# A change to a kernel

A Trainium2 kernel in raw Bass. Each change is traced through the code before it is run; then its result is given, and at the end why.

## The inputs

From the reference program:

~~~python
kernel_name = 'mk_seq_postln_d1_jaxref_r8_88e634'
~~~

The reference program's inputs, by name, type and shape:

~~~text
L0_attn_hidden_states: float32 [4, 512, 256]
L0_attn_Wq: float32 [256, 256]
L0_attn_Wk: float32 [256, 256]
L0_attn_Wv: float32 [256, 256]
L0_attn_Wb: float32 [256, 8]
L0_attn_conv_q: float32 [256, 4]
L0_attn_conv_k: float32 [256, 4]
L0_attn_conv_v: float32 [256, 4]
L0_attn_norm_w: float32 [32]
L0_attn_Wo: float32 [256, 256]
L0_ffn_Wr: float32 [256, 8]
L0_ffn_Wg: float32 [8, 256, 176]
L0_ffn_Wu: float32 [8, 256, 176]
L0_ffn_Wd: float32 [8, 176, 256]
~~~

## The kernel

This version passes the check below. Parts that the changes do not touch are left out, as marked.

~~~python
from contextlib import ExitStack
import concourse.bass as bass
from concourse import mybir
F32 = mybir.dt.float32
F32R = mybir.dt.float32r
I32 = mybir.dt.int32
ALU = mybir.AluOpType
ACT = mybir.ActivationFunctionType
AX = mybir.AxisListType
P = 128
B, T, D = 4, 512, 256
H, DH, TAPS = 8, 32, 4
HG, HL = 2, 4
C = 32
NC = T // C
G = HG * NC
KT = D // P
TT = T // P
E, I, TOP = 8, 176, 2
F = E * I
FT = F // P
BANK = 512
L2_EPS, RMS_EPS, LN_EPS = 1e-6, 1e-5, 1e-5
MAGIC = float(0x5F3759DF)
HT_CHUNKS = [(0, 4), (4, 8), (8, FT)]
NHT = len(HT_CHUNKS)
STEPS = TT * E + 4
DVE_PREPARE, DVE_MIX, DVE_EXPERTS = 28, 117, 25
def wide(ap):
    return ap.bitcast(F32)
def blocks(ap):
    return ap.rearrange("p (g i) -> p g i", i=C)
def along(ap, n):
    return ap.unsqueeze(2).broadcast_to((ap.shape[0], ap.shape[1], n))
def build(nc, x, wq, wk, wv, wb, cq, ck, cv, norm_w, wo, wr, wg, wu, wd, out):
    ctx = ExitStack()
    FIRST, LAST = 0, B - 1
    def sb(name, shape, dt=F32):
        return ctx.enter_context(nc.sbuf_tensor(name, shape, dt))
    def sem(name):
        return ctx.enter_context(nc.semaphore(name))
    with ctx:
# ... lines 43 to 47 left out
        wd_hi, wd_lo = (sb(f"wd_{s}", [P, FT, D], F32R) for s in ("hi", "lo"))
        taps = sb("taps", [P, 3, HG, TAPS])
        norm_col = sb("norm_col", [P, 1])
        wr_raw = sb("wr_raw", [P, KT, E])
        wb_raw = sb("wb_raw", [P, KT, E])
        ident = sb("ident", [P, P])
        eye = sb("eye", [P, C])
        causal = sb("causal", [P, C])
        before = sb("before", [P, E, E])
        xT_hi, xT_lo = (sb(f"xT_{s}", [P, KT, T], F32R) for s in ("hi", "lo"))
        y = sb("y", [P, 3, HG * T])
        tok = sb("tok", [P, 3, G * C])
        big = sb("big", [P, 2 * G * C])
        bd1 = sb("bd1", [P, G, HL, C])
        bd2 = sb("bd2", [P, G, HL, C])
        zb = sb("zb", [P, G * C])
        R = sb("R", [P, G, 2 * C])
        A = sb("A", [P, C * C])
        X = sb("X", [P, C * C])
# ... lines 67 to 71 left out
        x2 = sb("x2", [P, TT, D])
        stats, mv = sb("stats", [P, TT, 6]), sb("mv", [P, TT, 2])
        x2T_hi, x2T_lo = (sb(f"x2T_{s}", [P, KT, T], F32R) for s in ("hi", "lo"))
        lg, pr = sb("lg", [P, TT, E]), sb("pr", [P, TT, E])
        rank, cw = sb("rank", [P, TT, E]), sb("cw", [P, TT, E])
        row = sb("row", [P, 4, TT])
        sg = sb("sg", [P, 2, I])
        h = sb("h", [P, F])
        hT_hi, hT_lo = (sb(f"hT_{s}", [P, 2, 4, P], F32R) for s in ("hi", "lo"))
# ... lines 81 to 87 left out
        kn, TTr, Mx, QeT = (tok[:, 0, :] for _ in range(4))
        qn, Qe = (tok[:, 1, :] for _ in range(2))
        knf, pt = (tok[:, 2, :] for _ in range(2))
        Mt, otok, of = (zb[:] for _ in range(3))
        Y = zb[:, 0:256]
        pair, tie = (zb[:, j * TT * E * E:(j + 1) * TT * E * E].rearrange("p (t e f) -> p t e f", t=TT, e=E) for j in range(2))
        rhs1 = big[:].rearrange("p (g n) -> p g n", n=2 * C)
        prod = big[:]
        Nst, PU = (big[:, j * G * C:(j + 1) * G * C].rearrange("p (g n) -> p g n", n=C) for j in range(2))
        on, sqo = big[:, 0:G * C], big[:, G * C:2 * G * C]
        x1 = big[:, 0:TT * D].rearrange("p (t n) -> p t n", t=TT)
        WU = R
        S = A[:].rearrange("p (r c n) -> p r c n", r=HG, c=NC)
        of_hi, of_lo = (w[:].rearrange("p k t -> p (k t)") for w in (xT_hi, xT_lo))
        yout = x2
        wb_wide = A[:, 0:KT * P].rearrange("p (k n) -> p k n", k=KT)
        def pieces():
            for e in range(E):
                yield gu_hi[:, :, e, :], gu_lo[:, :, e, :], (wg[e], wu[e]), KT
            for f in range(0, FT, 2):
                n = min(2, FT - f)
                yield wd_hi[:, f:f + n, :], wd_lo[:, f:f + n, :], wd.rearrange("e i n -> (e i) n")[f * P:(f + n) * P, :], n
        PIECES = list(pieces())
        slots = [h[:, k * KT * 2 * I:(k + 1) * KT * 2 * I] for k in range(2)]
        def slot(j):
            hi = PIECES[j][0]
            n = hi.shape[1] * hi.shape[2]
            return slots[j % 2][:, 0:n].rearrange("p (t n) -> p t n", t=hi.shape[1])
        def loaded(j):
            return 16 * sum(2 if i < E else 1 for i in range(j % 2, j + 1, 2))
        BETWEEN = [range(0, 2), range(2, 6), range(6, 10), range(10, 14)]
        def earlier(b, k):
            return not isinstance(b, int) or b >= k
        TRANSPOSE_AT = {4: (0, 0), 7: (0, 1), 1: (1, 2)}
        DOWN_AT = {5: (0, 0), 0: (1, 1), 2: (1, 2)}
        def due(table, n):
            t, e = divmod(n, E)
            if e in table and 0 <= t - table[e][0] < TT:
                return t - table[e][0], table[e][1]
            return None
        pa = ctx.enter_context(nc.psum_tensor("pa", [P, 4, BANK], F32))
        pg = [ctx.enter_context(nc.psum_tensor(f"pg{i}", [P, BANK], F32)) for i in range(2)]
        ph = ctx.enter_context(nc.psum_tensor("ph", [P, BANK], F32))
        py = ctx.enter_context(nc.psum_tensor("py", [P, BANK], F32))
        paf = pa[:].rearrange("p r n -> p (r n)")
        pa64 = paf.rearrange("p (g n) -> p g n", n=2 * C)
        names = """ld_x ld_res ld_small ld_w ld_slot0 ld_slot1 st_out
            const_ok split_ok stage_free zero_ok
            xT_ready xT_hi_done xT_lo_done proj_ready tap_done proj_free th_done silu_done tok_done
            sq_done rs_done norm_done bdKt_done knf_done rhs1_done bdK_done mm1_done pt_done A_done
            bdP_done inv_done mul_done TT_done bdT_done mm2_done wu_done mm4_done m_done n_done
            mm3_done qe_done pu_done mt_done bdM_done qet_done bdQe_done s_done rec_done o_ready
            otok_done sqo_done ro_done on_done of_done of_hi_done of_lo_done wo_ready x1_done pm_done down_done x2_done
            x2T_ready x2T_hi_done x2T_lo_done lg_ready lm_done exp_done cw_done
            gu_ready silu2_done h_done hT_ready hT_hi_done hT_lo_done y1_done out_ok
            dve_p dve_a dve_m pool_a""".split()
        s = {n: sem(n) for n in names}
        def steps(step, first, last):
            if step:
                for n in range(first, last):
                    step(n)
# ... lines 149 to 152 left out
            def load_x(b):
                if b is not FIRST:
                    sp.wait_ge(s["rs_done"], b)
                sp.dma_start(xin[:], x[bass.ds(b, 1), :, :].rearrange("o (t p) n -> p (o t) n", p=P)).then_inc(s["ld_x"], 16)
            def load_res(b):
                if b is not LAST:
                    sp.wait_ge(s["tok_done"], 3 * (b + 2))
                else:
                    sp.wait_ge(s["x1_done"], b)
                sp.dma_start(xres[:], x[bass.ds(b, 1), :, :].rearrange("o (t p) n -> p (o t) n", p=P)).then_inc(s["ld_res"], 16)
            def store(b):
                sp.wait_ge(s["out_ok"], (b + 1))
                sp.dma_start(out[bass.ds(b, 1), :, :].rearrange("o (t p) n -> p (o t) n", p=P), yout[:]).then_inc(s["st_out"], 16)
# ... lines 166 to 199 left out
        def _(pe):
            def three(dst, a_hi, a_lo, b_hi, b_lo, first, last):
                pe.matmul(dst, a_hi, b_hi, start=first, stop=False)
                pe.matmul(dst, a_hi, b_lo, start=False, stop=False)
                return pe.matmul(dst, a_lo, b_hi, start=False, stop=last)
            def x_transposes(b):
                pe.wait_ge(s["ld_x"], 16 * (b + 1))
                if b is not FIRST:
                    pe.wait_ge(s["proj_free"], 7 * b)
                if earlier(b, 2):
                    pe.wait_ge(s["cw_done"], b - 1)
                for k in range(KT):
                    for t in range(TT):
                        last = pe.transpose(pa[:, k, t * P:(t + 1) * P], xin[:, t, k * P:(k + 1) * P], ident[:])
                    last.then_inc(s["xT_ready"], 1)
# ... lines 215 to 228 left out
            def gram(b):
                if b is not LAST:
                    pe.wait_ge(s["proj_free"], 7 * (b + 2))
                else:
                    pe.wait_ge(s["cw_done"], b)
                pe.wait_ge(s["rhs1_done"], b + 1)
                pe.wait_ge(s["bdK_done"], b + 1)
                for g in range(G):
                    last = pe.matmul(pa64[:, g, :], bd1[:, g, :, :].rearrange("p h i -> p (h i)"), rhs1[:, g, :], start=True, stop=True)
                last.then_inc(s["mm1_done"], 1)
            def solve(b):
                pe.wait_ge(s["norm_done"], 4 * (b + 1))
                pe.wait_ge(s["A_done"], b + 1)
                pe.wait_ge(s["pt_done"], b + 1)
                pe.wait_ge(s["bdT_done"], b + 1)
                for r in range(4):
                    for g in range(8 * r, 8 * r + 8):
                        last = pe.matmul(pa64[:, g, :], bd1[:, g, :, :].rearrange("p h i -> p (h i)"), R[:, g, :], start=True, stop=True)
                    last.then_inc(s["mm2_done"], 1)
                pe.wait_ge(s["bdKt_done"], b + 1)
                for r in range(4):
                    pe.wait_ge(s["wu_done"], 4 * b + r + 1)
                    for g in range(8 * r, 8 * r + 8):
                        last = pe.matmul(pa64[:, g, :], bd2[:, g, :, :].rearrange("p h i -> p (h i)"), WU[:, g, :], start=True, stop=True)
                    last.then_inc(s["mm4_done"], 1)
                pe.wait_ge(s["bdP_done"], b + 1)
                for r in range(4):
                    pe.wait_ge(s["m_done"], 4 * b + r + 1)
                    pe.wait_ge(s["n_done"], 4 * b + r + 1)
                    for g in range(8 * r, 8 * r + 8):
                        last = pe.matmul(pa64[:, g, :], bd2[:, g, :, :].rearrange("p h i -> p (h i)"), WU[:, g, :], start=True, stop=True)
                    last.then_inc(s["mm3_done"], 1)
            def recurrence(b, step):
                pe.wait_ge(s["qe_done"], 4 * (b + 1))
                pe.wait_ge(s["pu_done"], 4 * (b + 1))
                pe.wait_ge(s["bdM_done"], b + 1)
                for c in range(1, NC - 1):
                    pe.wait_ge(s["s_done"], (NC - 1) * b + c)
                    for hg in range(HG):
                        at = (c % 2) * HG * C + hg * C
                        last = pe.matmul(pa[:, 0, at:at + C], bd1[:, hg * NC + c, :, :].rearrange("p h i -> p (h i)"), S[:, hg, c, :], start=True, stop=True)
                    last.then_inc(s["rec_done"], 1)
                    step(c)
            def outputs(b):
                pe.wait_ge(s["bdQe_done"], b + 1)
                pe.wait_ge(s["s_done"], (NC - 1) * (b + 1))
                for hg in range(HG):
                    for c in range(NC):
                        last = pe.matmul(pa[:, 2 + hg, c * C:(c + 1) * C], bd2[:, hg * NC + c, :, :].rearrange("p h i -> p (h i)"), S[:, hg, c, :], start=True, stop=True)
                    last.then_inc(s["o_ready"], 1)
            def out_projection(b):
                pe.wait_ge(s["otok_done"], HG * (b + 1))
                pe.wait_ge(s["of_lo_done"], b + 1)
                for t in range(TT):
                    for hg in range(HG):
                        at = hg * T + t * P
                        last = three(pa[:, t, 0:D], of_hi[:, at:at + P], of_lo[:, at:at + P], wo_hi[:, hg, :], wo_lo[:, hg, :], hg == 0, hg == HG - 1)
                    last.then_inc(s["wo_ready"], 1)
            def router(b):
                pe.wait_ge(s["x2_done"], b + 1)
                for k in range(KT):
                    for t in range(TT):
                        last = pe.transpose(pa[:, k, t * P:(t + 1) * P], x2[:, t, k * P:(k + 1) * P], ident[:])
                    last.then_inc(s["x2T_ready"], 1)
                pe.wait_ge(s["x2T_lo_done"], KT * (b + 1))
                for t in range(TT):
                    for k in range(KT):
                        a, c = (w[:, k, t * P:(t + 1) * P] for w in (x2T_hi, x2T_lo))
                        last = three(pa[:, 2, t * E:(t + 1) * E], a, c, wr_hi[:, k, :], wr_lo[:, k, :], k == 0, k == KT - 1)
                last.then_inc(s["lg_ready"], 1)
            def transposes(m, t, j):
                f0, f1 = HT_CHUNKS[j]
                if t or j:
                    pe.wait_ge(s["hT_lo_done"], NHT * (TT * m + t) + j)
                pe.wait_ge(s["h_done"], TT * E * m + t * E + (f1 * P - 1) // I + 1)
                for f in range(f0, f1):
                    last = pe.transpose(ph[:, (f - f0) * P:(f - f0 + 1) * P], h[:, f * P:(f + 1) * P], ident[:])
                last.then_inc(s["hT_ready"], 1)
            def down(m, t, j):
                if j == 0 and t:
                    pe.wait_ge(s["y1_done"], TT * m + t)
                pe.wait_ge(s["hT_lo_done"], NHT * (TT * m + t) + j + 1)
                at = (NHT * t + j) % 2
                f0, f1 = HT_CHUNKS[j]
                for f in range(f0, f1):
                    last = three(py[:, 0:D], hT_hi[:, at, f - f0, :], hT_lo[:, at, f - f0, :], wd_hi[:, f, :], wd_lo[:, f, :], f == 0, f == FT - 1)
                last.then_inc(s["down_done"], 1)
# ... lines 316 to 328 left out
            def body(b, prepares, step):
                if prepares:
                    x_transposes(b + 1)
                    projections(b + 1)
                steps(step, 0, 2)
                gram(b)
                steps(step, 2, 18)
                solve(b)
                recurrence(b, lambda c: steps(step, 17 + c, 18 + c) if c < 11 else None)
                outputs(b)
                steps(step, 28, STEPS)
                out_projection(b)
                router(b)
# ... lines 342 to 353 left out
        def _(act):
            def spread(dst, src, done):
                for q in range(HL):
                    rows = slice(q * C, q * C + C)
                    last = act.activation(dst[rows, :, q, :], blocks(src[rows]), ACT.Copy)
                last.then_inc(done, 1)
            def x_split(b):
                if earlier(b, 2):
                    act.wait_ge(s["wo_ready"], TT * (b - 1))
                for k in range(KT):
                    act.wait_ge(s["xT_ready"], KT * b + k + 1)
                    act.activation(xT_hi[:, k, :], pa[:, k, :], ACT.Copy).then_inc(s["xT_hi_done"], 1)
            def taps_and_silu(b):
                act.wait_ge(s["proj_free"], 7 * b + 1)
                act.activation(blocks_of_beta(th), btr.rearrange("p (c r) -> p r c", r=C)[:, 0:HG, :], ACT.Tanh, scale=0.5).then_inc(s["th_done"], 1)
                for j in range(3):
                    for hg in range(HG):
                        n = HG * j + hg
                        act.wait_ge(s["proj_ready"], 7 * b + n + 2)
                        act.activation(y[:, j, hg * T:(hg + 1) * T], pa[:, (n + 3) % 4, :], ACT.Copy,
                                       scale=taps[:, j, hg, TAPS - 1:TAPS]).then_inc(s["tap_done"], 1)
                    if j:
                        silu(b, j - 1)
                silu(b, 2)
            def squares(b):
                for j in range(2):
                    act.wait_ge(s["tok_done"], 3 * b + j + 1)
                    act.activation(sq[:, j * 1024:(j + 1) * 1024], tok[:, j, :], ACT.Square).then_inc(s["sq_done"], 1)
            def silu(b, j):
                act.wait_ge(s["proj_free"], 7 * b + 1 + HG * (j + 1))
                act.activation(y[:, j, :], y[:, j, :], ACT.Silu).then_inc(s["silu_done"], 1)
            def spread_k(b):
                act.wait_ge(s["knf_done"], b + 1)
                spread(bd1, knf, s["bdK_done"])
            def spread_k_tokens(b):
                act.wait_ge(s["norm_done"], 4 * b + 1)
                spread(bd2, kn, s["bdKt_done"])
            def take_p(b):
                act.wait_ge(s["A_done"], b + 1)
                act.activation(blocks(pt), pa64[:, :, C:2 * C], ACT.Copy).then_inc(s["pt_done"], 1)
            def take_solved(b):
                act.wait_ge(s["TT_done"], b + 1)
                spread(bd1, TTr, s["bdT_done"])
                for r in range(4):
                    act.wait_ge(s["mm2_done"], 4 * b + r + 1)
                    act.activation(WU[:, 8 * r:8 * r + 8, :], pa64[:, 8 * r:8 * r + 8, :], ACT.Copy).then_inc(s["wu_done"], 1)
                for r in range(4):
                    act.wait_ge(s["m_done"], 4 * b + r + 1)
                    act.activation(Nst[:, 8 * r:8 * r + 8, :], pa64[:, 8 * r:8 * r + 8, C:2 * C], ACT.Copy).then_inc(s["n_done"], 1)
                act.wait_ge(s["mm4_done"], 4 * (b + 1))
                act.wait_ge(s["pm_done"], b + 1)
                spread(bd2, pt, s["bdP_done"])
                act.wait_ge(s["mt_done"], b + 1)
                spread(bd1, Mt, s["bdM_done"])
                for r in range(4):
                    act.wait_ge(s["qe_done"], 4 * b + r + 1)
                    act.activation(PU[:, 8 * r:8 * r + 8, :], pa64[:, 8 * r:8 * r + 8, C:2 * C], ACT.Copy).then_inc(s["pu_done"], 1)
                act.wait_ge(s["qet_done"], b + 1)
                spread(bd2, QeT, s["bdQe_done"])
            def normalise_o(b):
                act.wait_ge(s["otok_done"], HG * (b + 1))
                act.activation(sqo, otok, ACT.Square).then_inc(s["sqo_done"], 1)
            def take_of(b):
                act.wait_ge(s["of_done"], b + 1)
                act.activation(of_hi, of, ACT.Copy).then_inc(s["of_hi_done"], 1)
            def x2_split(b):
                if b is not FIRST:
                    act.wait_ge(s["gu_ready"], TT * E * b)
                for k in range(KT):
                    act.wait_ge(s["x2T_ready"], KT * b + k + 1)
                    act.activation(x2T_hi[:, k, :], pa[:, k, :], ACT.Copy).then_inc(s["x2T_hi_done"], 1)
                act.wait_ge(s["lm_done"], b + 1)
                act.activation(pr[:], lg[:], ACT.Exp).then_inc(s["exp_done"], 1)
# ... lines 427 to 441 left out
            def blocks_of_beta(ap):
                return ap[:].rearrange("p (r c) -> p r c", r=HG)
            act.wait_ge(s["zero_ok"], 1)
            def high_parts(part):
                for j in BETWEEN[part]:
                    act.wait_ge(s[f"ld_slot{j % 2}"], loaded(j))
                    act.activation(PIECES[j][0], slot(j), ACT.Copy).then_inc(s["mul_done"], 1)
            def body(b, prepares, step):
                if prepares:
                    x_split(b + 1)
                spread_k(b)
                if prepares:
                    taps_and_silu(b + 1)
                spread_k_tokens(b)
                steps(step, 0, 2)
                take_p(b)
                steps(step, 2, 18)
                if step is None:
                    high_parts(1)
                    high_parts(2)
                take_solved(b)
                steps(step, 18, 28)
                if prepares:
                    squares(b + 1)
                if step is None:
                    high_parts(3)
                normalise_o(b)
                steps(step, 28, STEPS)
                take_of(b)
                x2_split(b)
# ... lines 472 to 482 left out
        def _(pool):
            def normalise(b):
                k_rs, q_rs = rs[:, 0:G], rs[:, G:2 * G]
                pool.wait_ge(s["rs_done"], b + 1)
                pool.tensor_tensor(blocks(kn), blocks(tok[:, 0, :]), along(k_rs, C), ALU.mult).then_inc(s["norm_done"], 1)
                pool.wait_ge(s["norm_done"], 4 * b + 1)
                pool.tensor_tensor(R[:, :, 0:C], blocks(kn), along(nbeta[:], C), ALU.mult).then_inc(s["norm_done"], 1)
                pool.tensor_tensor(blocks(qn), blocks(tok[:, 1, :]), along(q_rs, C), ALU.mult).then_inc(s["norm_done"], 1)
                pool.wait_ge(s["tok_done"], 3 * (b + 1))
                pool.tensor_tensor(R[:, :, C:2 * C], blocks(tok[:, 2, :]), along(beta[:], C), ALU.mult).then_inc(s["norm_done"], 1)
            def mask_p(b):
                pool.wait_ge(s["pt_done"], b + 1)
                pool.tensor_tensor(blocks(pt), blocks(pt), causal[:].unsqueeze(1).broadcast_to((P, G, C)), ALU.mult).then_inc(s["pm_done"], 1)
            def normalise_o(b):
                pool.wait_ge(s["ro_done"], b + 1)
                pool.tensor_tensor(blocks(on), blocks(otok), along(ro[:], C), ALU.mult).then_inc(s["on_done"], 1)
                pool.wait_ge(s["of_hi_done"], b + 1)
                pool.tensor_tensor(of_lo, of, wide(of_hi), ALU.subtract).then_inc(s["of_lo_done"], 1)
            own = [0]
            def settled(ins):
                own[0] += 1
                ins.then_inc(s["pool_a"], 1)
                pool.wait_ge(s["pool_a"], own[0])
# ... lines 506 to 511 left out
            settled(pool.memset(before[:], 1.0))
            pool.affine_select(out=before[:], in_=before[:], compare_op=ALU.is_gt, fill=0.0, base=0, pattern=[[1, E], [-1, E]], channel_multiplier=0).then_inc(s["const_ok"], 1)
            def low_parts(part):
                for j in BETWEEN[part]:
                    pool.wait_ge(s["mul_done"], j + 1)
                    pool.tensor_tensor(PIECES[j][1], slot(j), wide(PIECES[j][0]), ALU.subtract).then_inc(s["stage_free"], 1)
            def body(b, prepares, first=False):
                mask_p(b)
                if first:
                    low_parts(1)
                    low_parts(2)
                    low_parts(3)
                normalise_o(b)
                if prepares:
                    normalise(b + 1)
# ... lines 527 to 533 left out
        def _(dve):
            class Own:
                def __init__(self, semaphore, per_batch):
                    self.sem, self.per, self.n, self.b = semaphore, per_batch, 0, 0
                def begin(self, b, n=0):
                    self.b, self.n = b, n
                def __call__(self, ins):
                    self.n += 1
                    ins.then_inc(self.sem, 1)
                    return self.n
                def wait(self, k=None):
                    dve.wait_ge(self.sem, self.per * self.b + (self.n if k is None else k))
# ... lines 546 to 560 left out
            def moments(o, st, m, var):
                o(dve.tensor_tensor(m[:, :, 0], st[:, :, 1], st[:, :, 4], ALU.add))
                o(dve.tensor_tensor(m[:, :, 1], st[:, :, 1], st[:, :, 4], ALU.subtract))
                o(dve.tensor_tensor(var, st[:, :, 2], st[:, :, 5], ALU.add))
                o.wait()
                o(dve.tensor_scalar(var, var, 1.0 / D, LN_EPS, ALU.mult, ALU.add))
                o(dve.scalar_tensor_tensor(m[:, :, 1], m[:, :, 1], 0.25, m[:, :, 1], ALU.mult, ALU.mult))
                o(dve.tensor_scalar(m[:, :, 0], m[:, :, 0], 0.5, None, ALU.mult))
                o.wait()
                o(dve.tensor_tensor(var, var, m[:, :, 1], ALU.add))
                o.wait()
            def x_split(b):
                own_p.begin(b)
                for k in range(KT):
                    dve.wait_ge(s["xT_hi_done"], KT * b + k + 1)
                    dve.tensor_tensor(xT_lo[:, k, :], pa[:, k, :], wide(xT_hi[:, k, :]), ALU.subtract).then_inc(s["xT_lo_done"], 1)
            def convolve(b):
                dve.wait_ge(s["proj_ready"], 7 * b + 1)
                dve.transpose(btr, pa[:, 2, :]).then_inc(s["proj_free"], 1)
                for j in range(3):
                    last = [0, 0]
                    for shift in range(1, TAPS):
                        for hg in range(HG):
                            n = HG * j + hg
                            if shift == 1:
                                dve.wait_ge(s["tap_done"], 6 * b + n + 1)
                            else:
                                own_p.wait(last[hg])
                            at = y[:, j, hg * T + shift:(hg + 1) * T]
                            ins = dve.scalar_tensor_tensor(at, pa[:, (n + 3) % 4, 0:T - shift], taps[:, j, hg, TAPS - 1 - shift:TAPS - shift], at, ALU.mult, ALU.add)
                            if shift == TAPS - 1:
                                ins.then_inc(s["proj_free"], 1)
                            else:
                                last[hg] = own_p(ins)
                    if j == 0:
                        dve.wait_ge(s["th_done"], b + 1)
                        own_p(dve.tensor_scalar(beta[:], th[:], 0.5, 0.5, ALU.mult, ALU.add))
                        own_p(dve.tensor_scalar(nbeta[:], th[:], -0.5, -0.5, ALU.mult, ALU.add))
            def norms(b):
                if earlier(b, 1):
                    dve.wait_ge(s["bdQe_done"], b)
                for j in range(3):
                    to_tokens(b, j)
                for j in range(2):
                    dve.wait_ge(s["sq_done"], 2 * b + j + 1)
                    k = own_p(dve.tensor_reduce(ss[:, j * G:(j + 1) * G], blocks(sq[:, j * 1024:(j + 1) * 1024]), AX.X, ALU.add))
                own_p.wait()
                own_p(dve.tensor_scalar(ss[:], ss[:], L2_EPS, None, ALU.add))
                own_p.wait()
                rsqrt(own_p, ss[:], ri[:], rt[:], rs[:])
                dve.tensor_scalar(rs[:, G:2 * G], rs[:, G:2 * G], float(DH) ** -0.5, None, ALU.mult).then_inc(s["rs_done"], 1)
                assert own_p.n == DVE_PREPARE, own_p.n
            def to_tokens(b, j):
                dve.wait_ge(s["silu_done"], 3 * b + j + 1)
                dve.transpose(tok[:, j, :], y[:, j, :]).then_inc(s["tok_done"], 1)
            def k_to_channels(b):
                own.begin(b)
                dve.wait_ge(s["norm_done"], 4 * (b + 1))
                dve.transpose(knf, kn).then_inc(s["knf_done"], 1)
            def to_channels(b):
                own(dve.transpose(rhs1[:, :, 0:C], R[:, :, 0:C]))
                dve.transpose(rhs1[:, :, C:2 * C], blocks(qn)).then_inc(s["rhs1_done"], 1)
            A3, X3 = (m[:].rearrange("p (i j) -> p i j", j=C) for m in (A, X))
            def cube(at, rows, size):
                return prod[:, at:at + rows * size * size].rearrange("p (i c j) -> p i c j", c=size, j=size)
            def Y3(k, size):
                return Y[:, k * size * size:(k + 1) * size * size].rearrange("p (i j) -> p i j", j=size)
            def invert(b, step):
# ... lines 629 to 655 left out
                                own(dve.tensor_reduce(o3, cube(k * each, rows, size), AX.X, ALU.add))
                    size *= 2
                own.wait()
                dve.wait_ge(s["bdKt_done"], b + 1)
                dve.transpose(blocks(TTr).rearrange("p g i -> p i g"), X3[:]).then_inc(s["TT_done"], 1)
            def take_m(b):
                for r in range(4):
                    dve.wait_ge(s["mm4_done"], 4 * b + r + 1)
                    gs = slice(8 * r, 8 * r + 8)
                    dve.tensor_tensor(blocks(Mx)[:, gs, :], pa64[:, gs, 0:C], eye[:].unsqueeze(1).broadcast_to((P, 8, C)), ALU.add).then_inc(s["m_done"], 1)
                dve.wait_ge(s["m_done"], 4 * (b + 1))
                dve.transpose(Mt, Mx).then_inc(s["mt_done"], 1)
            def recurrence(b, step):
                for r in range(4):
                    dve.wait_ge(s["mm3_done"], 4 * b + r + 1)
                    gs = slice(8 * r, 8 * r + 8)
                    dve.tensor_tensor(blocks(Qe)[:, gs, :], pa64[:, gs, 0:C], blocks(qn)[:, gs, :], ALU.add).then_inc(s["qe_done"], 1)
                dve.wait_ge(s["qe_done"], 4 * (b + 1))
                dve.transpose(QeT, Qe).then_inc(s["qet_done"], 1)
                N4 = Nst.rearrange("p (r c) n -> p r c n", r=HG)
                own(dve.memset(S[:, :, 0, :], 0.0))
                dve.wait_ge(s["n_done"], 4 * (b + 1))
                own.wait()
                dve.tensor_copy(S[:, :, 1, :], N4[:, :, 0, :]).then_inc(s["s_done"], 1)
                for c in range(1, NC - 1):
                    dve.wait_ge(s["rec_done"], (NC - 2) * b + c)
                    at = (c % 2) * HG * C
                    dve.tensor_tensor(S[:, :, c + 1, :], pa[:, 0, at:at + HG * C].rearrange("p (r n) -> p r n", r=HG), N4[:, :, c, :], ALU.add).then_inc(s["s_done"], 1)
                    step(c)
            def take_output(b):
                for hg in range(HG):
                    dve.wait_ge(s["o_ready"], HG * b + hg + 1)
                    dve.wait_ge(s["pu_done"], 4 * (b + 1))
                    gs = slice(hg * NC, (hg + 1) * NC)
                    dve.tensor_tensor(blocks(otok)[:, gs, :], pa[:, 2 + hg, :].rearrange("p (c n) -> p c n", n=C), PU[:, gs, :], ALU.add).then_inc(s["otok_done"], 1)
            def normalise_o(b):
                dve.wait_ge(s["sqo_done"], b + 1)
                own(dve.tensor_reduce(so[:, 0:G], blocks(sqo), AX.X, ALU.add))
                own.wait()
                own(dve.tensor_scalar(so[:, 0:G], so[:, 0:G], 1.0 / DH, RMS_EPS, ALU.mult, ALU.add))
                own.wait()
                rsqrt(own, so[:, 0:G], io[:, 0:G], to[:, 0:G], ro[:, 0:G])
                dve.tensor_copy(to[:, 0:1], so[:, 0:1]).then_inc(s["ro_done"], 1)
            def o_to_channels(b):
                dve.wait_ge(s["on_done"], b + 1)
                dve.transpose(of, on).then_inc(s["of_done"], 1)
# ... lines 702 to 773 left out
                    dve.tensor_tensor(hT_lo[:, k % 2, 0:f1 - f0, :], ph[:, 0:(f1 - f0) * P].rearrange("p (f n) -> p f n", n=P), wide(hT_hi[:, k % 2, 0:f1 - f0, :]), ALU.subtract).then_inc(s["hT_lo_done"], 1)
# ... lines 775 to 818 left out
            def body(b, prepares, step):
                k_to_channels(b)
                if prepares:
                    x_split(b + 1)
                to_channels(b)
                if prepares:
                    convolve(b + 1)
                steps(step, 0, 2)
                place = iter(range(2, 18))
                def within_inversion():
                    n = next(place, None)
                    if step and n is not None:
                        step(n)
                invert(b, within_inversion)
                for n in place:
                    steps(step, n, n + 1)
                take_m(b)
                recurrence(b, lambda c: steps(step, 17 + c, 18 + c) if c < 11 else None)
                if prepares:
                    norms(b + 1)
                take_output(b)
                normalise_o(b)
                steps(step, 28, STEPS)
                o_to_channels(b)
                if step is None:
                    dve.wait_ge(s["stage_free"], len(PIECES))
                    dve.tensor_copy(rs2[:, 0:1], va2[:, 0:1]).then_inc(s["split_ok"], 1)
                layer_norm(b)
                route(b)
# ... lines 848 to 858 left out
NAMES = ["hidden_states", "Wq", "Wk", "Wv", "Wb", "conv_q", "conv_k", "conv_v", "norm_w", "Wo"]
_INS = [f"L0_attn_{n}" for n in NAMES] + [f"L0_ffn_{n}" for n in ("Wr", "Wg", "Wu", "Wd")]
def kernel(**inputs):
    import numpy as np
    import concourse.bacc as bacc
    from concourse.bass_utils import run_bass_kernel_spmd
    nc = bacc.Bacc("TRN2", target_bir_lowering=False, num_devices=1)
    arrays, args = {}, []
    for name in _INS:
        a = np.ascontiguousarray(inputs[name])
        arrays[f"in_{name}"] = a
        args.append(nc.dram_tensor(f"in_{name}", a.shape, mybir.dt.from_np(a.dtype), kind="ExternalInput").ap())
    args.append(nc.dram_tensor("out_x", (B, T, D), F32, kind="ExternalOutput").ap())
# ... lines 872 to 874 left out
~~~

## The check

Each version is built for the chip and then run in the instruction-level simulator with its race detector on. The run must end, and the outputs must be finite and agree with the reference within bounds. A version can fail by a data race, a semaphore race, a deadlock, NaN or inf, wrong values, a read of memory that it has not written, or a refusal by the build. The simulator fills memory that was never written with NaN and refuses most reads of bytes that still belong to an earlier tile. The race detector takes semaphore waits and drains, with what follows from them, as order. Queue order serves between TensorE's matmuls and transposes, except in the row-tile case below; on another engine it does not order a compute instruction's write after an earlier compute instruction's read, whatever the distance. It also counts as data races, when nothing orders them, two engines on one PSUM bank and 32-partition quadrant, reads included; two matmuls from different row tiles of one tiling mode into one bank and quadrant; and two Pool instructions in which different Q7 cores both read or both write the same 16 partitions, the cores being counted from each operand's start partition. A wait on an engine's compute instruction covers its earlier compute instructions. Most reads of SBUF or PSUM bytes last written under another tensor's name are refused, padding included.

## Change 1, to the kernel above

~~~diff
--- before.py
+++ after.py
@@ -3,6 +3,7 @@
 from concourse import mybir
 F32 = mybir.dt.float32
 F32R = mybir.dt.float32r
+F16 = mybir.dt.float16
 I32 = mybir.dt.int32
 ALU = mybir.AluOpType
 ACT = mybir.ActivationFunctionType
@@ -25,7 +26,7 @@
 HT_CHUNKS = [(0, 4), (4, 8), (8, FT)]
 NHT = len(HT_CHUNKS)
 STEPS = TT * E + 4
-DVE_PREPARE, DVE_MIX, DVE_EXPERTS = 28, 117, 25
+DVE_PREPARE, DVE_MIX, DVE_EXPERTS = 28, 147, 25
 def wide(ap):
     return ap.bitcast(F32)
 def blocks(ap):
@@ -48,8 +49,6 @@
         wd_hi, wd_lo = (sb(f"wd_{s}", [P, FT, D], F32R) for s in ("hi", "lo"))
         taps = sb("taps", [P, 3, HG, TAPS])
         norm_col = sb("norm_col", [P, 1])
-        wr_raw = sb("wr_raw", [P, KT, E])
-        wb_raw = sb("wb_raw", [P, KT, E])
         ident = sb("ident", [P, P])
         eye = sb("eye", [P, C])
         causal = sb("causal", [P, C])
@@ -58,8 +57,9 @@
         y = sb("y", [P, 3, HG * T])
         tok = sb("tok", [P, 3, G * C])
         big = sb("big", [P, 2 * G * C])
-        bd1 = sb("bd1", [P, G, HL, C])
-        bd2 = sb("bd2", [P, G, HL, C])
+        bd1, bd2 = (sb(f"bd{j}", [P, 2, G, HL, C], F16) for j in (1, 2))
+        halves = [sb(f"halves{j}", [P, 2, G * C], F16) for j in range(2)]
+        R_h = sb("R_h", [P, 2, G, 2 * C], F16)
         zb = sb("zb", [P, G * C])
         R = sb("R", [P, G, 2 * C])
         A = sb("A", [P, C * C])
@@ -72,9 +72,7 @@
         x2 = sb("x2", [P, TT, D])
         stats, mv = sb("stats", [P, TT, 6]), sb("mv", [P, TT, 2])
         x2T_hi, x2T_lo = (sb(f"x2T_{s}", [P, KT, T], F32R) for s in ("hi", "lo"))
-        lg, pr = sb("lg", [P, TT, E]), sb("pr", [P, TT, E])
-        rank, cw = sb("rank", [P, TT, E]), sb("cw", [P, TT, E])
-        row = sb("row", [P, 4, TT])
+        cw = sb("cw", [P, TT, E])
         sg = sb("sg", [P, 2, I])
         h = sb("h", [P, F])
         hT_hi, hT_lo = (sb(f"hT_{s}", [P, 2, 4, P], F32R) for s in ("hi", "lo"))
@@ -93,11 +91,16 @@
         pair, tie = (zb[:, j * TT * E * E:(j + 1) * TT * E * E].rearrange("p (t e f) -> p t e f", t=TT, e=E) for j in range(2))
         rhs1 = big[:].rearrange("p (g n) -> p g n", n=2 * C)
         prod = big[:]
+        wr_raw, wb_raw = (zb[:, j * KT * E:(j + 1) * KT * E].rearrange("p (k e) -> p k e", e=E) for j in range(2))
+        S_new = zb[:, 0:HG * C].rearrange("p (r n) -> p r n", r=HG)
+        lg, pr, rank = (zb[:, 2 * TT * E * E + j * TT * E:2 * TT * E * E + (j + 1) * TT * E].rearrange("p (t e) -> p t e", e=E) for j in range(3))
+        row = zb[:, 2 * TT * E * E + 3 * TT * E:2 * TT * E * E + 3 * TT * E + 4 * TT].rearrange("p (j t) -> p j t", t=TT)
         Nst, PU = (big[:, j * G * C:(j + 1) * G * C].rearrange("p (g n) -> p g n", n=C) for j in range(2))
         on, sqo = big[:, 0:G * C], big[:, G * C:2 * G * C]
         x1 = big[:, 0:TT * D].rearrange("p (t n) -> p t n", t=TT)
-        WU = R
-        S = A[:].rearrange("p (r c n) -> p r c n", r=HG, c=NC)
+        WU_h = R[:].rearrange("p g n -> p (g n)").bitcast(F16).rearrange("p (s g n) -> p s g n", s=2, n=2 * C)
+        rhs_h = [a.bitcast(F16).rearrange("p (g n) -> p g n", n=2 * C) for a in (A[:], zb[:])]
+        S_h = A[:].bitcast(F16).rearrange("p (s r c n) -> p s r c n", s=2, r=HG, c=NC)
         of_hi, of_lo = (w[:].rearrange("p k t -> p (k t)") for w in (xT_hi, xT_lo))
         yout = x2
         wb_wide = A[:, 0:KT * P].rearrange("p (k n) -> p k n", k=KT)
@@ -135,6 +138,9 @@
             const_ok split_ok stage_free zero_ok
             xT_ready xT_hi_done xT_lo_done proj_ready tap_done proj_free th_done silu_done tok_done
             sq_done rs_done norm_done bdKt_done knf_done rhs1_done bdK_done mm1_done pt_done A_done
+            rhs_hi rhs_lo R_hi R_lo wl_done
+            K_hi K_lo bdK_low Kt_hi Kt_lo bdKt_low T_hi T_lo bdT_low P_hi P_lo bdP_low
+            M_hi M_lo bdM_low Q_hi Q_lo bdQe_low
             bdP_done inv_done mul_done TT_done bdT_done mm2_done wu_done mm4_done m_done n_done
             mm3_done qe_done pu_done mt_done bdM_done qet_done bdQe_done s_done rec_done o_ready
             otok_done sqo_done ro_done on_done of_done of_hi_done of_lo_done wo_ready x1_done pm_done down_done x2_done
@@ -202,6 +208,11 @@
                 pe.matmul(dst, a_hi, b_hi, start=first, stop=False)
                 pe.matmul(dst, a_hi, b_lo, start=False, stop=False)
                 return pe.matmul(dst, a_lo, b_hi, start=False, stop=last)
+            def three16(dst, bd, g, high, low):
+                b_hi, b_lo = (bd[:, part, g, :, :].rearrange("p h i -> p (h i)") for part in range(2))
+                pe.matmul(dst, b_hi, high, start=True, stop=False)
+                pe.matmul(dst, b_hi, low, start=False, stop=False)
+                return pe.matmul(dst, b_lo, high, start=False, stop=True)
             def x_transposes(b):
                 pe.wait_ge(s["ld_x"], 16 * (b + 1))
                 if b is not FIRST:
@@ -231,50 +242,56 @@
                     pe.wait_ge(s["proj_free"], 7 * (b + 2))
                 else:
                     pe.wait_ge(s["cw_done"], b)
-                pe.wait_ge(s["rhs1_done"], b + 1)
+                pe.wait_ge(s["rhs_lo"], b + 1)
                 pe.wait_ge(s["bdK_done"], b + 1)
+                pe.wait_ge(s["bdK_low"], b + 1)
                 for g in range(G):
-                    last = pe.matmul(pa64[:, g, :], bd1[:, g, :, :].rearrange("p h i -> p (h i)"), rhs1[:, g, :], start=True, stop=True)
+                    last = three16(pa64[:, g, :], bd1, g, rhs_h[0][:, g, :], rhs_h[1][:, g, :])
                 last.then_inc(s["mm1_done"], 1)
             def solve(b):
-                pe.wait_ge(s["norm_done"], 4 * (b + 1))
+                pe.wait_ge(s["R_lo"], b + 1)
                 pe.wait_ge(s["A_done"], b + 1)
                 pe.wait_ge(s["pt_done"], b + 1)
                 pe.wait_ge(s["bdT_done"], b + 1)
+                pe.wait_ge(s["bdT_low"], b + 1)
                 for r in range(4):
                     for g in range(8 * r, 8 * r + 8):
-                        last = pe.matmul(pa64[:, g, :], bd1[:, g, :, :].rearrange("p h i -> p (h i)"), R[:, g, :], start=True, stop=True)
+                        last = three16(pa64[:, g, :], bd1, g, R_h[:, 0, g, :], R_h[:, 1, g, :])
                     last.then_inc(s["mm2_done"], 1)
                 pe.wait_ge(s["bdKt_done"], b + 1)
+                pe.wait_ge(s["bdKt_low"], b + 1)
                 for r in range(4):
-                    pe.wait_ge(s["wu_done"], 4 * b + r + 1)
+                    pe.wait_ge(s["wl_done"], 4 * b + r + 1)
                     for g in range(8 * r, 8 * r + 8):
-                        last = pe.matmul(pa64[:, g, :], bd2[:, g, :, :].rearrange("p h i -> p (h i)"), WU[:, g, :], start=True, stop=True)
+                        last = three16(pa64[:, g, :], bd2, g, WU_h[:, 0, g, :], WU_h[:, 1, g, :])
                     last.then_inc(s["mm4_done"], 1)
                 pe.wait_ge(s["bdP_done"], b + 1)
+                pe.wait_ge(s["bdP_low"], b + 1)
                 for r in range(4):
                     pe.wait_ge(s["m_done"], 4 * b + r + 1)
                     pe.wait_ge(s["n_done"], 4 * b + r + 1)
                     for g in range(8 * r, 8 * r + 8):
-                        last = pe.matmul(pa64[:, g, :], bd2[:, g, :, :].rearrange("p h i -> p (h i)"), WU[:, g, :], start=True, stop=True)
+                        last = three16(pa64[:, g, :], bd2, g, WU_h[:, 0, g, :], WU_h[:, 1, g, :])
                     last.then_inc(s["mm3_done"], 1)
             def recurrence(b, step):
                 pe.wait_ge(s["qe_done"], 4 * (b + 1))
                 pe.wait_ge(s["pu_done"], 4 * (b + 1))
                 pe.wait_ge(s["bdM_done"], b + 1)
+                pe.wait_ge(s["bdM_low"], b + 1)
                 for c in range(1, NC - 1):
                     pe.wait_ge(s["s_done"], (NC - 1) * b + c)
                     for hg in range(HG):
                         at = (c % 2) * HG * C + hg * C
-                        last = pe.matmul(pa[:, 0, at:at + C], bd1[:, hg * NC + c, :, :].rearrange("p h i -> p (h i)"), S[:, hg, c, :], start=True, stop=True)
+                        last = three16(pa[:, 0, at:at + C], bd1, hg * NC + c, S_h[:, 0, hg, c, :], S_h[:, 1, hg, c, :])
                     last.then_inc(s["rec_done"], 1)
                     step(c)
             def outputs(b):
                 pe.wait_ge(s["bdQe_done"], b + 1)
+                pe.wait_ge(s["bdQe_low"], b + 1)
                 pe.wait_ge(s["s_done"], (NC - 1) * (b + 1))
                 for hg in range(HG):
                     for c in range(NC):
-                        last = pe.matmul(pa[:, 2 + hg, c * C:(c + 1) * C], bd2[:, hg * NC + c, :, :].rearrange("p h i -> p (h i)"), S[:, hg, c, :], start=True, stop=True)
+                        last = three16(pa[:, 2 + hg, c * C:(c + 1) * C], bd2, hg * NC + c, S_h[:, 0, hg, c, :], S_h[:, 1, hg, c, :])
                     last.then_inc(s["o_ready"], 1)
             def out_projection(b):
                 pe.wait_ge(s["otok_done"], HG * (b + 1))
@@ -355,8 +372,11 @@
             def spread(dst, src, done):
                 for q in range(HL):
                     rows = slice(q * C, q * C + C)
-                    last = act.activation(dst[rows, :, q, :], blocks(src[rows]), ACT.Copy)
+                    last = act.activation(dst[rows, 0, :, q, :], blocks(src[rows, 0, :]), ACT.Copy)
                 last.then_inc(done, 1)
+            def high(b, src, k, done):
+                act.activation(halves[k][:, 0, :], src, ACT.Copy).then_inc(done, 1)
+                act.wait_ge(done, b + 1)
             def x_split(b):
                 if earlier(b, 2):
                     act.wait_ge(s["wo_ready"], TT * (b - 1))
@@ -384,32 +404,41 @@
                 act.activation(y[:, j, :], y[:, j, :], ACT.Silu).then_inc(s["silu_done"], 1)
             def spread_k(b):
                 act.wait_ge(s["knf_done"], b + 1)
-                spread(bd1, knf, s["bdK_done"])
+                high(b, knf, 0, s["K_hi"])
+                spread(bd1, halves[0], s["bdK_done"])
+                act.wait_ge(s["rhs1_done"], b + 1)
+                act.activation(rhs_h[0], rhs1, ACT.Copy).then_inc(s["rhs_hi"], 1)
             def spread_k_tokens(b):
-                act.wait_ge(s["norm_done"], 4 * b + 1)
-                spread(bd2, kn, s["bdKt_done"])
+                high(b, kn, 1, s["Kt_hi"])
+                spread(bd2, halves[1], s["bdKt_done"])
+                act.activation(R_h[:, 0, :, :], R[:], ACT.Copy).then_inc(s["R_hi"], 1)
             def take_p(b):
                 act.wait_ge(s["A_done"], b + 1)
                 act.activation(blocks(pt), pa64[:, :, C:2 * C], ACT.Copy).then_inc(s["pt_done"], 1)
+                act.wait_ge(s["bdKt_low"], b + 1)
+                act.wait_ge(s["pm_done"], b + 1)
+                high(b, pt, 1, s["P_hi"])
             def take_solved(b):
                 act.wait_ge(s["TT_done"], b + 1)
-                spread(bd1, TTr, s["bdT_done"])
+                high(b, TTr, 0, s["T_hi"])
+                spread(bd1, halves[0], s["bdT_done"])
                 for r in range(4):
                     act.wait_ge(s["mm2_done"], 4 * b + r + 1)
-                    act.activation(WU[:, 8 * r:8 * r + 8, :], pa64[:, 8 * r:8 * r + 8, :], ACT.Copy).then_inc(s["wu_done"], 1)
+                    act.activation(WU_h[:, 0, 8 * r:8 * r + 8, :], pa64[:, 8 * r:8 * r + 8, :], ACT.Copy).then_inc(s["wu_done"], 1)
                 for r in range(4):
                     act.wait_ge(s["m_done"], 4 * b + r + 1)
                     act.activation(Nst[:, 8 * r:8 * r + 8, :], pa64[:, 8 * r:8 * r + 8, C:2 * C], ACT.Copy).then_inc(s["n_done"], 1)
                 act.wait_ge(s["mm4_done"], 4 * (b + 1))
-                act.wait_ge(s["pm_done"], b + 1)
-                spread(bd2, pt, s["bdP_done"])
+                spread(bd2, halves[1], s["bdP_done"])
                 act.wait_ge(s["mt_done"], b + 1)
-                spread(bd1, Mt, s["bdM_done"])
+                high(b, Mt, 0, s["M_hi"])
+                spread(bd1, halves[0], s["bdM_done"])
                 for r in range(4):
                     act.wait_ge(s["qe_done"], 4 * b + r + 1)
                     act.activation(PU[:, 8 * r:8 * r + 8, :], pa64[:, 8 * r:8 * r + 8, C:2 * C], ACT.Copy).then_inc(s["pu_done"], 1)
                 act.wait_ge(s["qet_done"], b + 1)
-                spread(bd2, QeT, s["bdQe_done"])
+                high(b, QeT, 1, s["Q_hi"])
+                spread(bd2, halves[1], s["bdQe_done"])
             def normalise_o(b):
                 act.wait_ge(s["otok_done"], HG * (b + 1))
                 act.activation(sqo, otok, ACT.Square).then_inc(s["sqo_done"], 1)
@@ -490,9 +519,24 @@
                 pool.tensor_tensor(blocks(qn), blocks(tok[:, 1, :]), along(q_rs, C), ALU.mult).then_inc(s["norm_done"], 1)
                 pool.wait_ge(s["tok_done"], 3 * (b + 1))
                 pool.tensor_tensor(R[:, :, C:2 * C], blocks(tok[:, 2, :]), along(beta[:], C), ALU.mult).then_inc(s["norm_done"], 1)
+            def low(b, src, k, before, done):
+                pool.wait_ge(before, b + 1)
+                pool.tensor_tensor(halves[k][:, 1, :], src, halves[k][:, 0, :], ALU.subtract).then_inc(done, 1)
+            def low_starts(b):
+                low(b, knf, 0, s["K_hi"], s["K_lo"])
+                pool.wait_ge(s["rhs_hi"], b + 1)
+                pool.tensor_tensor(rhs_h[1], rhs1, rhs_h[0], ALU.subtract).then_inc(s["rhs_lo"], 1)
+                low(b, kn, 1, s["Kt_hi"], s["Kt_lo"])
+                pool.wait_ge(s["R_hi"], b + 1)
+                pool.tensor_tensor(R_h[:, 1, :, :], R[:], R_h[:, 0, :, :], ALU.subtract).then_inc(s["R_lo"], 1)
             def mask_p(b):
                 pool.wait_ge(s["pt_done"], b + 1)
                 pool.tensor_tensor(blocks(pt), blocks(pt), causal[:].unsqueeze(1).broadcast_to((P, G, C)), ALU.mult).then_inc(s["pm_done"], 1)
+                low(b, pt, 1, s["P_hi"], s["P_lo"])
+            def low_later(b):
+                low(b, TTr, 0, s["T_hi"], s["T_lo"])
+                low(b, Mt, 0, s["M_hi"], s["M_lo"])
+                low(b, QeT, 1, s["Q_hi"], s["Q_lo"])
             def normalise_o(b):
                 pool.wait_ge(s["ro_done"], b + 1)
                 pool.tensor_tensor(blocks(on), blocks(otok), along(ro[:], C), ALU.mult).then_inc(s["on_done"], 1)
@@ -516,10 +560,13 @@
                     pool.wait_ge(s["mul_done"], j + 1)
                     pool.tensor_tensor(PIECES[j][1], slot(j), wide(PIECES[j][0]), ALU.subtract).then_inc(s["stage_free"], 1)
             def body(b, prepares, first=False):
+                low_starts(b)
                 mask_p(b)
                 if first:
                     low_parts(1)
                     low_parts(2)
+                low_later(b)
+                if first:
                     low_parts(3)
                 normalise_o(b)
                 if prepares:
@@ -569,6 +616,12 @@
                 o.wait()
                 o(dve.tensor_tensor(var, var, m[:, :, 1], ALU.add))
                 o.wait()
+            def spread_low(b, dst, k, before, done):
+                dve.wait_ge(before, b + 1)
+                for q in range(HL):
+                    rows = slice(q * C, q * C + C)
+                    last = dve.tensor_copy(dst[rows, 1, :, q, :], blocks(halves[k][rows, 1, :]))
+                last.then_inc(done, 1)
             def x_split(b):
                 own_p.begin(b)
                 for k in range(KT):
@@ -598,7 +651,7 @@
                         own_p(dve.tensor_scalar(nbeta[:], th[:], -0.5, -0.5, ALU.mult, ALU.add))
             def norms(b):
                 if earlier(b, 1):
-                    dve.wait_ge(s["bdQe_done"], b)
+                    dve.wait_ge(s["Q_lo"], b)
                 for j in range(3):
                     to_tokens(b, j)
                 for j in range(2):
@@ -656,13 +709,19 @@
                                 own(dve.tensor_reduce(o3, cube(k * each, rows, size), AX.X, ALU.add))
                     size *= 2
                 own.wait()
-                dve.wait_ge(s["bdKt_done"], b + 1)
+                dve.wait_ge(s["R_lo"], b + 1)
                 dve.transpose(blocks(TTr).rearrange("p g i -> p i g"), X3[:]).then_inc(s["TT_done"], 1)
             def take_m(b):
+                spread_low(b, bd1, 0, s["T_lo"], s["bdT_low"])
+                for r in range(4):
+                    dve.wait_ge(s["wu_done"], 4 * b + r + 1)
+                    gs = slice(8 * r, 8 * r + 8)
+                    dve.tensor_tensor(WU_h[:, 1, gs, :], pa64[:, gs, :], WU_h[:, 0, gs, :], ALU.subtract).then_inc(s["wl_done"], 1)
                 for r in range(4):
                     dve.wait_ge(s["mm4_done"], 4 * b + r + 1)
                     gs = slice(8 * r, 8 * r + 8)
                     dve.tensor_tensor(blocks(Mx)[:, gs, :], pa64[:, gs, 0:C], eye[:].unsqueeze(1).broadcast_to((P, 8, C)), ALU.add).then_inc(s["m_done"], 1)
+                spread_low(b, bd2, 1, s["P_lo"], s["bdP_low"])
                 dve.wait_ge(s["m_done"], 4 * (b + 1))
                 dve.transpose(Mt, Mx).then_inc(s["mt_done"], 1)
             def recurrence(b, step):
@@ -672,15 +731,23 @@
                     dve.tensor_tensor(blocks(Qe)[:, gs, :], pa64[:, gs, 0:C], blocks(qn)[:, gs, :], ALU.add).then_inc(s["qe_done"], 1)
                 dve.wait_ge(s["qe_done"], 4 * (b + 1))
                 dve.transpose(QeT, Qe).then_inc(s["qet_done"], 1)
+                spread_low(b, bd1, 0, s["M_lo"], s["bdM_low"])
                 N4 = Nst.rearrange("p (r c) n -> p r c n", r=HG)
-                own(dve.memset(S[:, :, 0, :], 0.0))
+                own(dve.memset(S_h[:, :, :, 0, :], 0.0))
                 dve.wait_ge(s["n_done"], 4 * (b + 1))
                 own.wait()
-                dve.tensor_copy(S[:, :, 1, :], N4[:, :, 0, :]).then_inc(s["s_done"], 1)
-                for c in range(1, NC - 1):
-                    dve.wait_ge(s["rec_done"], (NC - 2) * b + c)
-                    at = (c % 2) * HG * C
-                    dve.tensor_tensor(S[:, :, c + 1, :], pa[:, 0, at:at + HG * C].rearrange("p (r n) -> p r n", r=HG), N4[:, :, c, :], ALU.add).then_inc(s["s_done"], 1)
+                for c in range(NC - 1):
+                    if c == 0:
+                        own(dve.tensor_copy(S_new[:], N4[:, :, 0, :]))
+                        own(dve.tensor_copy(S_h[:, 0, :, 1, :], N4[:, :, 0, :]))
+                    else:
+                        dve.wait_ge(s["rec_done"], (NC - 2) * b + c)
+                        at = (c % 2) * HG * C
+                        product = pa[:, 0, at:at + HG * C].rearrange("p (r n) -> p r n", r=HG)
+                        own(dve.tensor_tensor(S_h[:, 0, :, c + 1, :], product, N4[:, :, c, :], ALU.add))
+                        own(dve.tensor_tensor(S_new[:], product, N4[:, :, c, :], ALU.add))
+                    own.wait()
+                    dve.tensor_tensor(S_h[:, 1, :, c + 1, :], S_new[:], S_h[:, 0, :, c + 1, :], ALU.subtract).then_inc(s["s_done"], 1)
                     step(c)
             def take_output(b):
                 for hg in range(HG):
@@ -821,8 +888,10 @@
                 if prepares:
                     x_split(b + 1)
                 to_channels(b)
+                spread_low(b, bd1, 0, s["K_lo"], s["bdK_low"])
                 if prepares:
                     convolve(b + 1)
+                spread_low(b, bd2, 1, s["Kt_lo"], s["bdKt_low"])
                 steps(step, 0, 2)
                 place = iter(range(2, 18))
                 def within_inversion():
@@ -833,7 +902,8 @@
                 for n in place:
                     steps(step, n, n + 1)
                 take_m(b)
-                recurrence(b, lambda c: steps(step, 17 + c, 18 + c) if c < 11 else None)
+                recurrence(b, lambda c: steps(step, 17 + c, 18 + c) if 1 <= c < 11 else None)
+                spread_low(b, bd2, 1, s["Q_lo"], s["bdQe_low"])
                 if prepares:
                     norms(b + 1)
                 take_output(b)
@@ -862,7 +932,7 @@
     import numpy as np
     import concourse.bacc as bacc
     from concourse.bass_utils import run_bass_kernel_spmd
-    nc = bacc.Bacc("TRN2", target_bir_lowering=False, num_devices=1)
+    nc = bacc.Bacc("TRN2", target_bir_lowering=False, num_devices=1, dynamic_dma_scratch_size=1024)
     arrays, args = {}, []
     for name in _INS:
         a = np.ascontiguousarray(inputs[name])
~~~

### Trace

1. The hunks in order.
 - Constants: `F16`; `DVE_MIX` 117 to 147.
 - SBUF: `wr_raw`, `wb_raw`, `lg`, `pr`, `rank`, `row` become views of `zb`. `bd1`, `bd2` become `[P, 2, G, HL, C]` fp16. `halves` and `R_h` are new.
 - Views: `S_new` on `zb`, `WU_h` on `R`, `rhs_h` on `A` and `zb`, `S_h` on `A`.
 - Semaphores: 23 new.
 - PE: `three16`; waits for the low parts in gram, solve, recurrence and outputs.
 - ACT: `high` writes `halves[k][:, 0]`, `spread` reads it; `rhs_hi`, `R_hi`, `P_hi` are added.
 - Pool: `low` writes `halves[k][:, 1]`; `low_starts`, `low_later`.
 - DVE: `spread_low`, `wl_done`, a recurrence in two fp16 parts; changed waits before TTr and in norms.
 - Build: `dynamic_dma_scratch_size=1024`.

2. Shapes and space. `A` holds 4096 bytes, which is 2048 fp16, equal to G*2C = 32*64 and to S_h 2*2*16*32. `R` holds 8192 bytes, 4096 fp16, equal to WU_h 2*32*64. bd is 2*32*128*2 = 16384 bytes, as before. In `zb`, pair and tie end at 512, lg/pr/rank at 608, row at 624, under 1024. Growth is halves 8192 + R_h 8192 = 16384 bytes; the removed tensors give 576, and the scratch falls to 1024. Against the 16 KiB carveout of the Trainium skill's SBUF page, net growth is 448 bytes. The total cannot be formed, since allocations are left out. The printed DMAs issue from SP, which is hardware descriptor generation and needs no ring in SBUF.

3. Does `DVE_MIX` match? The old recurrence counted one `own`, the memset. The new one adds two for each c in 0..14, 30 in all: 117 + 30 = 147. `spread_low` and `wl_done` do not use `own`. s_done still rises 15 times per batch.

4. `halves[0]`, high half: can T_hi overwrite it while K is still being read? ACT's K spread precedes `R_hi`; Pool's K_lo precedes `R_lo`, which waits R_hi; DVE waits `R_lo` before `TT_done`; ACT waits TT_done. Both readers are covered. For M_hi, ACT's T spread is covered by bdT_done, PE, mm2_done; Pool's T_lo by DVE's spread_low before `mt_done`. For the next K_hi, bdM_done runs through PE to rec_done and then DVE's `knf_done`. The low half: DVE reads K before TT_done, T before mt_done, M before the next knf_done, each ahead of the next Pool write.

5. `halves[1]`: P_hi follows `bdKt_low` and `pm_done`. pm_done follows pt_done, an ACT instruction after the Kt spread, and Pool's Kt_lo. Q_hi follows qet_done, which follows mm3_done and so bdP_done; DVE's read of P_lo precedes mt_done. The next Kt_hi comes after knf_done, behind o_ready and bdQe_low. It dropped the norm_done wait, yet `knf_done` itself follows norm_done 4(b+1).

6. `tok` reuse. TTr over kn: the removed `bdKt_done` wait is replaced by R_lo, which on Pool is after Kt_lo and thus Kt_hi. Mx over TTr: `spread_low(b, bd1, 0, s["T_lo"], ...)` comes first. QeT over Mx: the Mt transpose is earlier on DVE than the instructions whose qe_done is waited for. pt over knf: K_lo, rhs_lo, mm1_done, A_done order Pool's and ACT's reads. norms(b+1) waits `Q_lo` for the current batch, covering both readers of QeT.

7. `zb` and `A`. rhs_h[1] is written by Pool after rhs_hi, which follows rhs1_done, issued on DVE after the previous route; exp_done is presumably taken inside route, which is left out. PE reads it in gram, and the inversion's writes follow mm1. Does `S_new` clobber Mt while ACT or Pool reads it? DVE's spread_low on `M_lo` stands before c = 0, and M_lo follows M_hi. otok then overwrites S_new after o_ready, behind all s_done. The prologue readers of wr_raw and wb_raw are left out; the first new write to zb sits behind chains through Pool, ACT and DVE.

8. Recurrence trips. c = 0: copies to S_new and S_h high, `own.wait()`, low subtract, s_done 1. c = 7: waits rec_done 7, whose PE matmuls waited s_done 7, the increment of the subtract at c = 6; so rewriting S_new is ordered after its read. c = 14: writes slot 15, s_done 15, rec_done 14 is the last increment. `step(0)` is excluded by `1 <= c < 11`. product is the only PSUM input of each DVE instruction, as the PSUM page demands, and every fp16 output is SBUF.

9. WU. ACT writes WU_h high over R after mm2, for which PE waited R_lo, so R's high and low conversions have ended. DVE waits `wu_done` r+1, reads bank r (8*64*4 = 2048 bytes), and PE's mm4 waits `wl_done` r+1. ACT may then read bank r+1, a different bank. Group 0's DVE read and ACT's read of bank 0 are ordered by wu_done.

10. bd buffers. T goes into bd1 after mm1, M after mm2, P into bd2 after mm4 on both ACT and DVE, Q after mm3. PE waits both parts each time. Off-diagonal zeros come from left-out lines, unchanged by the diff. ACT waits zero_ok; DVE's first low write follows K_hi.

11. Could the chain deadlock? DVE: knf, rhs1, wait K_lo; ACT gives K_hi before it waits rhs1_done. Pool's low_starts needs K_hi, rhs_hi, Kt_hi, R_hi, all before ACT's take_p. take_p needs bdKt_low, which DVE gives before invert, and pm_done, which Pool gives after low_starts. On the first batch, ACT runs P_hi, high_parts 1 and 2, T_hi, M_hi, Q_hi, part 3; Pool runs the same order of low parts. DVE's bdQe_low follows recurrence steps, and ACT's steps 18..27 come after take_solved, whose last wait on DVE is for qet_done. Every wait has an earlier producer.

12. Values. Each product keeps hi*hi, hi*lo and lo*hi in fp32 PSUM, with `start=True` only on the first and the three adjacent, so no other group in the bank clears a partial sum midway. fp16 range is the limit: normalised k, gated v and states should stay far below 65504, and two parts hold about 22 bits.

13. Forecast: no fault is found in the printed lines. The riskiest new access is S_new written over Mt, closed by the M_lo wait; remaining doubt lies in total space, the left-out prologue and route, and router selection near ties. A pass is expected.

Verdict before the run: it passes the check (chance of passing: 77 in 100).

### Result

The version passed the check.

## Why change 1 passed

A near version failed with a data race:

~~~text
RaceCondition: Single-core race (core 0)
READ(hT_lo) without proper synchronization with prior op WRITE(hT_lo) which is DVE instruction #477, but this READ is only synchronized with DVE instructions through #475.
Prior Instruction I-5848 : DVE TensorTensor wait:S[hT_hi_done]>=R[DVE_tmp_5751] out=[dt.float32r@hT_lo_set+512:[[1024, 128], [1, 384]]] in=[dt.float32@ph_set:[[512, 128], [1, 384]], dt.float32@hT_hi_set+512:[[1024, 128], [1, 384]]] op=AluOpType.subtract  update:S[hT_lo_done]++1
[cut]
~~~

From that version to this one:

~~~diff
--- before.py
+++ after.py
@@ -903,5 +903,5 @@
                     steps(step, n, n + 1)
                 take_m(b)
-                recurrence(b, lambda c: steps(step, 17 + c, 18 + c) if c < 11 else None)
+                recurrence(b, lambda c: steps(step, 17 + c, 18 + c) if 1 <= c < 11 else None)
                 spread_low(b, bd2, 1, s["Q_lo"], s["bdQe_low"])
                 if prepares:
~~~

`invert` and the loop after it consume `place = iter(range(2, 18))`, so DVE has already issued step 17. The old recurrence started at c = 1, so `17 + c` continued at 18, and that start protected the old `c < 11` callback. The change starts DVE's loop at c = 0 and calls `step(c)` there. Only `1 <= c < 11` keeps step 17 from being issued twice; c = 1 to 10 then gives 18 to 27, matching PE, whose loop still starts at 1, and ACT's `steps(step, 18, 28)`.

The near version lacks only that bound. The message blames a DVE write of `hT_lo` at +512, 384 wide: slot 1, chunk (8, 11). By `TRANSPOSE_AT`, n = 17 is t = 2, e = 1, hence (1, 2), with k = 3·1 + 2 = 5, an odd slot, which fits. DVE's step body is left out and (3, 2) has the same shape, so the pairing is likely, not named: a repeated subtract writes the slot again (and raises `hT_lo_done` once too often), and PE's read of it is synchronized through #475 and not #477. The rule is from the code (each step once on each engine, counted semaphores) and the message.

The trace in hindsight. The forecast was right. Step 8 decided it: "`step(0)` is excluded by `1 <= c < 11`". It did not say that step 17 was already issued through `place`, nor that PE and ACT would not repeat it, and step 13 ranked `S_new` over Mt as the riskiest access instead. The sums recount: 147, 23 semaphores, 576 and 448 bytes. Steps 7 and 10 rest partly on left-out lines (`exp_done` presumably in route, the zeroing of bd1 and bd2), and step 2 could not form the space total. The pass settles the space, the prologue, route and the values in the simulator; it settles nothing about the chip.

To carry over. When a loop that also drives interleaved steps gains an earlier first trip, list the step numbers each engine issues, and check that none is repeated and that all engines still agree.
